# A change to a kernel

A Trainium2 kernel in raw Bass. Each change is traced through the code before it is run; then its result is given, and at the end why.

## The inputs

From the reference program:

~~~python
kernel_name = 'mk_xattn_ffn_d1_seqx_r8_81d914'
~~~

The reference program's inputs, by name, type and shape:

~~~text
x: float32 [8, 56, 128]
ctx_1024: float32 [8, 1500, 128]
mask_BxS_ik0: int32 [8, 56]
L0_xattn_Wq: float32 [128, 1024]
L0_xattn_Wkv: float32 [128, 2048]
L0_xattn_Wout: float32 [1024, 128]
L0_xattn_bout: float32 [128]
L0_ffn_w1: float32 [8, 128, 512]
L0_ffn_b1: float32 [8, 512]
L0_ffn_w2: float32 [8, 512, 128]
L0_ffn_b2: float32 [8, 128]
~~~

## The kernel

This version passes the check below. Parts that the changes do not touch are left out, as marked.

~~~python
from contextlib import ExitStack
import concourse.bass as bass
from concourse import mybir
F32 = mybir.dt.float32
F32R = mybir.dt.float32r
I32 = mybir.dt.int32
ALU = mybir.AluOpType
ACT = mybir.ActivationFunctionType
AX = mybir.AxisListType
HEADS = 16
DIM_HEAD = 64
SCALE = DIM_HEAD ** -0.5
MASK_NEG = 1000000.0
LN_EPS = 1e-5
GELU_CUBIC = 0.044715
GELU_SLOPE = 2.0 * (2.0 / 3.141592653589793) ** 0.5
P = 128
class Batch:
    def __init__(self, i, off):
        self.i, self.off, self.parity = i, off, off % 2
    def at(self, c, k):
        if self.i is None:
            return c * self.off + k
        return self.i * (2 * c) + (c * self.off + k)
    def later(self, n):
        return Batch(self.i, self.off + n)
class Tally:
    def __init__(self, per_round, rounds):
        self.per_round, self.rounds, self.n, self.i, self.start = per_round, rounds, 0, None, 0
    def enter(self, i):
        self.i, self.start = i, self.n
    def leave(self):
        assert self.n - self.start == self.per_round, (self.n - self.start, self.per_round)
        self.i, self.n = None, self.start + self.per_round * self.rounds
    def value(self, n=None):
        n = self.n if n is None else n
        return n if self.i is None else self.i * self.per_round + n
    def add(self):
        self.n += 1
        return self.value()
def wait(eng, sem, value):
    if not isinstance(value, int) or value > 0:
        eng.wait_ge(sem, value)
def xattn_ffn(nc, x_pairs, ctx, ctx_t, mask_q, wq_t, wk_t, wv_t, w_out, b_out, w1, b1_t, w2, b2, out):
    B, N, D = out.shape
    M = ctx.shape[1]
    E, _, FF = w1.shape
    TM = 12
    MT = M // TM
    Q = HEADS * N
    QT = Q // P
    CH = Q // 2
    KM = 3
    MC = M // KM
    PAIRS = B // 2
    ROUNDS = PAIRS - 1
    FT = FF // P
    HP = HEADS // 2
    TOK = 64
    RING = 3
    assert D == P and MT * TM == M and QT * P == Q and MC * KM == M and E == B and TM % RING == 0
    REFINE_AT, ATT_N_AT, CTX_HI_AT, Z_AT = (4, 1), (4, 2), (3, 2), (7, 1)
    CTXT_HI_AT = [(0, 1), (1, 1), (2, 1)]
    MAX_AT = [
# ... lines 65 to 69 left out
    QK_AT = [(0, 2), (1, 0), (1, 1), (1, 2)]
    SUM_AT, Y_AT, ZT_AT, HID_AT, OUT_AT = (3, 0), (5, 1), (8, 0), (8, 2), (11, 2)
    SUM_DRAINED = (3, 2)
    FOLD_AT = [(3, 0), (3, 1), (3, 2), (4, 0)]
    XNT_AT = (4, 1)
    SHIFT_AT = (0, 1)
    SEEDED = TM - 2
    assert all(len(m) == QT * KM and SHIFT_AT < m[0] for m in MAX_AT) and QK_AT[-1] < MAX_AT[1][0]
    FIRST_JOBS = 2 + 2 * QT * KM + 2 + 4
    ROUND_JOBS = 2 * (QT * KM + 2 + 2) + 4 + 4
    with ExitStack() as stack:
        def sb(name, shape, dt=F32):
            return stack.enter_context(nc.sbuf_tensor(name, shape, dt))
        def sem(name):
            return stack.enter_context(nc.semaphore(name))
# ... lines 85 to 101 left out
        att = sb("att", [P, Q])
        log_sum = sb("log_sum", [P, Q])
        inv_sum = sb("inv_sum", [P, Q])
        att_n = sb("att_n", [P, HEADS, P])
# ... lines 106 to 108 left out
        w_vo = sb("w_vo", [P, HEADS, P])
# ... lines 110 to 112 left out
        b2_sb = sb("b2_sb", [P, PAIRS, D])
        bout_sb = sb("bout_sb", [P, D])
        x_tok = sb("x_tok", [P, PAIRS, D])
        xn_tok = sb("xn_tok", [P, PAIRS, D])
        xn_t = sb("xn_t", [P, PAIRS, P])
        stats = sb("stats", [P, PAIRS, 6])
        meanvar = sb("meanvar", [P, PAIRS, 2])
        veps = sb("veps", [P, PAIRS])
        logv = sb("logv", [P, PAIRS])
        rstd0 = sb("rstd0", [P, PAIRS])
        corr = sb("corr", [P, PAIRS])
        rstd = sb("rstd", [P, PAIRS])
        mask_sb = sb("mask_sb", [P, B * QT], I32)
        negpen = sb("negpen", [P, B * QT])
        x1 = sb("x1", [P, D])
        x2 = sb("x2", [P, D])
        z = sb("z", [P, D])
        z_t = sb("z_t", [P, P])
        hid = sb("hid", [P, 2 * FT, TOK])
        hid_u = sb("hid_u", [P, 2 * FT, TOK])
        hid_e = sb("hid_e", [P, 2 * FT, TOK])
        out_sb = sb("out_sb", [P, D])
        ident = sb("ident", [P, P])
# ... lines 136 to 138 left out
        ps_s = stack.enter_context(nc.psum_tensor("ps_s", [P, 2, 2, 512], F32))
        ps_a = stack.enter_context(nc.psum_tensor("ps_a", [P, 2, 512], F32))
        ps_x = stack.enter_context(nc.psum_tensor("ps_x", [P, 2, 512], F32))
        x_in, wvo_in, small_in = sem("x_in"), sem("wvo_in"), sem("small_in")
        wqk_in = [sem("wqk_in_first_half"), sem("wqk_in_second_half")]
        ctxt_in, ctx_in, ffn_in, out_stored = sem("ctxt_in"), sem("ctx_in"), sem("ffn_in"), sem("out_stored")
# ... lines 145 to 153 left out
        job_ready, job_free = sem("job_ready"), sem("job_free")
        inv_ready, att_n_ready = sem("inv_ready"), sem("att_n_ready")
        var_ready, rstd_ready, z_ready = sem("var_ready"), sem("rstd_ready"), sem("z_ready")
        gelu_in_ready, gelu_exp_ready, gelu_ready = sem("gelu_in_ready"), sem("gelu_exp_ready"), sem("gelu_ready")
        gelu_capped, sigmoid_ready = sem("gelu_capped"), sem("sigmoid_ready")
        vec_step, act_step = sem("vec_step"), sem("act_step")
        block = stack.enter_context(nc.Block())
        def half(t):
            return t.rearrange("p (c q) -> p c q", c=2)
        def folded_heads(w, n):
            return w[:, :, :].rearrange("p (j r) d -> p r j d", r=2)[:, n % 2, 4 * (n // 2):4 * (n // 2) + 4, :]
        def queries_of(bank):
            return bank[:, 0:8 * N].rearrange("p (k e n) -> p k e n", k=4, e=2)
        def tokens_of(pair):
            return pair.pick(xn_t).rearrange("p (e n) -> p e n", e=2)[:, :, 0:N]
        def qk_columns(j):
            return qk[:, :, j * 4 * N:(j + 1) * 4 * N].rearrange("p e (k n) -> p k e n", n=N)
        def new_jobs():
            return Tally(ROUND_JOBS, ROUNDS)
        @block.sync
        def _(sp):
# ... lines 175 to 178 left out
            def load_batch(b):
                n = b.at(1, 0)
                wait(sp, ctxt_lo_ready, b.at(KM, 0))
                sp.dma_start(ctxt_raw[:, :], ctx_t[bass.ds(n, 1), :, :].rearrange("a d m -> d (a m)")).then_inc(ctxt_in, 16)
                wait(sp, ctx_lo_ready, b.at(KM, 0))
                sp.dma_start(ctx_raw[0:MT, :, :], ctx[bass.ds(n, 1), :, :].rearrange("a (t p) d -> p (a t) d", t=TM)).then_inc(ctx_in, 16)
            def load_experts(i):
                sp.dma_start(w1_sb[:, :, :], w1[bass.ds(i * 2, 2), :, :].rearrange("e d f -> d e f")).then_inc(ffn_in, 16)
                for e in range(2):
                    sp.dma_start(w2_sb[:, e, :, :], w2[bass.ds(i * 2 + e, 1), :, :].rearrange("a (t p) d -> p (a t) d", p=P)).then_inc(ffn_in, 16)
            def store_pair(i, drained):
                sp.wait_ge(job_free, drained)
                for e in range(2):
                    sp.dma_start(out[bass.ds(i * 2 + e, 1), :, :].rearrange("a n d -> (a n) d"),
                                 out_sb[TOK * e:TOK * e + N, :]).then_inc(out_stored, 16)
                sp.wait_ge(out_stored, 32 * i + 32)
            load_batch(Batch(None, 0))
            sp.dma_start(mask_sb[:, :], mask_q).then_inc(small_in, 16)
            sp.dma_start(b1_sb[:, :], b1_t).then_inc(small_in, 16)
            sp.dma_start(b2_sb[:, :, :], b2).then_inc(small_in, 16)
            sp.dma_start(bout_sb[:, :], b_out).then_inc(small_in, 16)
            sp.dma_start(wvo_raw[:, 0], wv_t).then_inc(wvo_in, 16)
# ... lines 201 to 209 left out
            load_batch(Batch(None, B - 1))
            store_pair(ROUNDS - 1, FIRST_JOBS + ROUNDS * ROUND_JOBS)
            load_experts(ROUNDS)
            store_pair(ROUNDS, FIRST_JOBS + ROUNDS * ROUND_JOBS + 2 + 2 + 2 + 4)
        @block.tensor
        def _(pe):
            jobs = new_jobs()
            def job():
                wait(pe, job_free, jobs.value(jobs.n - 1))
                bank = jobs.n % 2
                jobs.add()
                return ps_x[:, bank, :]
# ... lines 222 to 270 left out
            def probs_ctx(b, t, between=None):
                u = b.parity
                pe.wait_ge(ex_lo_ready, b.at(TM, t + 1))
                if t == 0:
                    pe.wait_ge(ctx_lo_ready, b.at(KM, KM))
                    wait(pe, att_ready, b.at(1, 0))
                terms = [(ctx_hi, ex_hi), (ctx_hi, ex_lo), (ctx_lo, ex_hi)]
                for n, (a, e) in enumerate(terms):
                    if n == 2 and between is not None:
                        between()
                    for c in range(2):
                        mm = nc.tensor.matmul(ps_a[:, c, 0:CH], a[0:MT, u, t, :], e[0:MT, t % RING, c * CH:(c + 1) * CH],
                                              start=(t == 0 and n == 0), stop=(t == TM - 1 and n == 2))
                mm.then_inc(pv_done, 1)
# ... lines 285 to 289 left out
            def sum_jobs(b):
                pe.wait_ge(ex_summed, b.at(TM - 1, TM - 1))
                for c in range(2):
                    nc.tensor.matmul(job()[:, 0:CH], ones[0:MT, :], ex_sum[0:MT, b.parity, c * CH:(c + 1) * CH],
                                     start=True, stop=True).then_inc(job_ready, 1)
            def y_job(pair):
                bank = job()
                pe.wait_ge(att_n_ready, pair.at_pair(1, 2) + 1)
                for h in range(HEADS):
                    mm = nc.tensor.matmul(bank[:, 0:D], att_n[:, h, :], w_vo[:, h, :], start=(h == 0), stop=(h == HEADS - 1))
                mm.then_inc(job_ready, 1)
            zt_drained = [None]
            def zt_job(pair):
                bank = job()
                pe.wait_ge(z_ready, pair.at_pair(1))
                nc.tensor.transpose(bank[:, 0:P], z[:, :], ident[:, :]).then_inc(job_ready, 1)
                zt_drained[0] = jobs.value()
            def hidden_job(pair):
                bank = job()
                pe.wait_ge(job_free, zt_drained[0])
                pe.wait_ge(ffn_in, pair.at_pair(1, 48))
                for e in range(2):
                    for f in range(FT):
                        g = e * FT + f
                        mm = nc.tensor.matmul(bank[:, g * TOK:(g + 1) * TOK], w1_sb[:, e, f * P:(f + 1) * P],
                                              z_t[:, e * TOK:(e + 1) * TOK], start=True, stop=True)
                mm.then_inc(job_ready, 1)
            def out_job(pair):
                bank = job()
                pe.wait_ge(gelu_ready, pair.at_pair(1))
                for e in range(2):
                    for f in range(FT):
                        mm = nc.tensor.matmul(bank[e * TOK:(e + 1) * TOK, 0:D], hid[:, e * FT + f, :], w2_sb[:, e, f, :],
                                              start=(f == 0), stop=(f == FT - 1))
                mm.then_inc(job_ready, 1)
            def iteration(b, prepare=True, pair=None):
                def jobs_at(at):
                    if at == SHIFT_AT:
                        for c in range(2):
                            shift_rows(job()[:, 0:CH], P, c, start=True).then_inc(job_ready, 1)
                    if b.off == 0 and at in FOLD_AT:
                        fold_vo_job(FOLD_AT.index(at))
                    if b.off == 0 and at == XNT_AT:
                        xnt_job(1, PAIRS, 2)
                    if b.off == 1 and at in QK_AT:
                        queries(job(), QK_AT.index(at), tokens_of(Pair(b.i, 1))).then_inc(job_ready, 1)
                    if b.off > 0 and at == SUM_AT:
                        sum_jobs(b.later(-1))
                    if prepare and at in MAX_AT[b.parity]:
                        k, t = divmod(MAX_AT[b.parity].index(at), QT)
                        if t == 0:
                            pe.wait_ge(ctxt_hi_ready, b.later(1).at(KM, k + 1))
                        if (k, t) == (0, 0):
                            pe.wait_ge(qk_hi_ready, b.later(1).at(1, 0))
                        max_job(b.later(1), k, t)
                    if pair is not None:
                        for place, do in ((Y_AT, y_job), (ZT_AT, zt_job), (HID_AT, hidden_job), (OUT_AT, out_job)):
                            if at == place:
                                do(pair)
                for t in range(TM):
                    scores(b, t, lambda: jobs_at((t, 0)))
                    jobs_at((t, 1))
                    if t >= 2:
                        probs_ctx(b, t - 2, lambda: jobs_at((t, 2)))
                    elif b.off > 0:
                        probs_ctx(b.later(-1), TM - 2 + t, lambda: jobs_at((t, 2)))
                    else:
                        jobs_at((t, 2))
# ... lines 358 to 389 left out
                iteration(Batch(i, 2), pair=Pair(i))
            jobs.leave()
            last = Batch(None, B - 1)
            iteration(last, prepare=False)
            for t in range(TM - 2, TM):
                probs_ctx(last, t)
            sum_jobs(last)
            pair = Pair(None, ROUNDS)
            y_job(pair)
            zt_job(pair)
            hidden_job(pair)
            out_job(pair)
        @block.scalar
        def _(act):
# ... lines 404 to 425 left out
            def att_out(b):
                act.wait_ge(pv_done, b.at(TM, TM))
                act.wait_ge(att_n_ready, b.at(1, 1))
                nc.scalar.copy(half(att[:, :]), ps_a[:, :, 0:CH]).then_inc(att_ready, 1)
            def inverse_sums(b):
                act.wait_ge(att_n_ready, b.at(1, 1))
                logs = []
                for c in range(2):
                    n = jobs.n
                    jobs.add()
                    act.wait_ge(job_ready, jobs.value(n + 1))
                    nc.scalar.activation(log_sum[:, c * CH:(c + 1) * CH], ps_x[:, n % 2, 0:CH], ACT.Ln).then_inc(act_step, 1)
                    logs.append(steps.add())
                for c in range(2):
                    cols = slice(c * CH, (c + 1) * CH)
                    act.wait_ge(act_step, logs[c])
                    nc.scalar.activation(inv_sum[:, cols], log_sum[:, cols], ACT.Exp, scale=-1.0).then_inc(inv_ready, 1)
            def inverse_std(first, end, value):
                act.wait_ge(var_ready, value)
                nc.scalar.activation(logv[:, first:end], veps[:, first:end], ACT.Ln).then_inc(act_step, 1)
                act.wait_ge(act_step, steps.add())
                nc.scalar.activation(rstd0[:, first:end], logv[:, first:end], ACT.Exp, scale=-0.5).then_inc(rstd_ready, 1)
            def gelu_exp(pair):
                act.wait_ge(gelu_in_ready, pair.at_pair(1))
                nc.scalar.activation(hid_e[:, :, :], hid_u[:, :, :], ACT.Exp, scale=-GELU_SLOPE).then_inc(gelu_exp_ready, 1)
            def gelu_sigmoid(pair):
                act.wait_ge(gelu_capped, pair.at_pair(1))
                nc.scalar.activation(hid_e[:, :, :], hid_u[:, :, :], ACT.Ln, bias=1.0).then_inc(act_step, 1)
                act.wait_ge(act_step, steps.add())
                nc.scalar.activation(hid_u[:, :, :], hid_e[:, :, :], ACT.Exp, scale=-1.0).then_inc(sigmoid_ready, 1)
            def iteration(b, prepare=True, pair=None):
                for t in range(TM):
                    if t == 0:
                        jobs.n += 2
                    if b.off == 1 and t == QK_AT[-1][0] + 1:
                        jobs.n += len(QK_AT)
                        act.wait_ge(job_free, jobs.value())
                        qk_hi_part(b.later(1))
                    if t == SUM_AT[0] and b.off > 0:
                        jobs.n += sum(at < SUM_AT for at in MAX_AT[b.parity]) if prepare else 0
                        inverse_sums(b.later(-1))
                        jobs.n += sum(at > SUM_AT for at in MAX_AT[b.parity]) if prepare else 0
                        jobs.n += 4 if pair is not None else 0
                    if pair is not None:
                        if t == Y_AT[0] + 1:
                            inverse_std(0, 1, pair.at_pair(3))
                        if t == HID_AT[0] + 2:
                            gelu_exp(pair)
                        if t == HID_AT[0] + 3:
                            gelu_sigmoid(pair)
                    exponentials(b, t)
                    if prepare and b.parity == 0 and t == 0:
                        qk_hi_part(b.later(1))
                    if t == 1 and b.off > 0:
                        att_out(b.later(-1))
                    if t + 2 < TM:
                        seed(b, t + 2)
            def drain_fold(n):
                act.wait_ge(fold_filled, n + 1)
                nc.scalar.copy(folded_heads(w_qk, n), ps_a[:, n % 2, :].rearrange("p (j d) -> p j d", d=P)).then_inc(fold_drained, 1)
            def drain_queries(j):
                act.wait_ge(qk_filled, j + 1)
                src = queries_of(ps_s[:, j // 2, j % 2, :])
                cols = slice(j * 4 * N, (j + 1) * 4 * N)
                nc.scalar.copy(qk_hi[:, 0, cols].rearrange("p (k n) -> p k n", n=N), src[:, :, 0, :])
                nc.scalar.copy(qk_columns(j), src).then_inc(qk_drained, 1)
            nc.scalar.preload_act_table_set("natural_log_exp_and_others")
            inverse_std(0, 1, 1)
            drain_fold(0)
            drain_fold(1)
            inverse_std(1, PAIRS, 2)
            drain_queries(0)
            drain_queries(1)
            drain_fold(2)
# ... lines 500 to 512 left out
            jobs.leave()
            steps.leave()
            last = Batch(None, B - 1)
            iteration(last, prepare=False)
            att_out(last)
            inverse_sums(last)
            pair = Pair(None, ROUNDS)
            inverse_std(0, 1, pair.at_pair(3))
            gelu_exp(pair)
            gelu_sigmoid(pair)
        @block.vector
        def _(dve):
# ... lines 525 to 527 left out
            def step(ins):
                ins.then_inc(vec_step, 1)
                dve.wait_ge(vec_step, steps.add())
            def filled():
                n = jobs.n
                dve.wait_ge(job_ready, jobs.value(n + 1))
                jobs.add()
                return ps_x[:, n % 2, :]
            def lo_part(b, t):
                slot = t % RING
                dve.wait_ge(ex_hi_ready, b.at(TM, t + 1))
                wait(dve, pv_done, b.at(TM, t - RING + 1))
                nc.vector.tensor_tensor(ex_lo[0:MT, slot, :], ex[0:MT, slot, :], ex_hi[0:MT, slot, :].bitcast(F32),
                                        ALU.subtract).then_inc(ex_lo_ready, 1)
            def max_part(k, t):
                nc.vector.tensor_reduce(chunk_max[:, k, t:t + 1], filled()[:, 0:MC], AX.X, ALU.max).then_inc(job_free, 1)
# ... lines 544 to 554 left out
            def ctxt_hi_chunk(b, k):
                dve.wait_ge(ctxt_in, b.at(16, 16))
                nc.vector.tensor_copy(ctxt_hi[:, b.parity, k * MC:(k + 1) * MC], ctxt_raw[:, k * MC:(k + 1) * MC]).then_inc(ctxt_hi_ready, 1)
            def ctx_hi_chunk(b, k):
                dve.wait_ge(ctx_in, b.at(16, 16))
                tiles = slice(k * TM // KM, (k + 1) * TM // KM)
                nc.vector.tensor_copy(ctx_hi[0:MT, b.parity, tiles, :], ctx_raw[0:MT, tiles, :]).then_inc(ctx_hi_ready, 1)
            def drain_sums(b):
                for c in range(2):
                    bank = filled()
                    cols = slice(c * CH, (c + 1) * CH)
                    dve.wait_ge(inv_ready, b.at(2, c + 1))
                    nc.vector.tensor_tensor(log_sum[:, cols], bank[:, 0:CH], inv_sum[:, cols], ALU.mult).then_inc(job_free, 1)
                drained[0] = jobs.value()
            def refine_inverse(b):
                dve.wait_ge(job_free, drained[0])
                step(nc.vector.scalar_tensor_tensor(out=inv_sum[:, :], in0=log_sum[:, :], scalar=2.0, in1=inv_sum[:, :],
                                                    op0=ALU.subtract, op1=ALU.mult, reverse0=True))
            def normalise_att(b):
                dve.wait_ge(att_ready, b.at(1, 1))
                nc.vector.tensor_tensor(att_n[:, :, TOK * b.parity:TOK * b.parity + N],
                                        att[:, :].rearrange("p (h n) -> p h n", n=N),
                                        inv_sum[:, :].rearrange("p (h n) -> p h n", n=N), ALU.mult).then_inc(att_n_ready, 1)
            def refine_rstd(first, end, value):
                c = slice(first, end)
                dve.wait_ge(rstd_ready, value)
                step(nc.vector.tensor_tensor(corr[:, c], veps[:, c], rstd0[:, c], ALU.mult))
                step(nc.vector.tensor_tensor(rstd[:, c], corr[:, c], rstd0[:, c], ALU.mult))
                step(nc.vector.tensor_scalar(corr[:, c], rstd[:, c], -0.5, 1.5, ALU.mult, ALU.add))
                step(nc.vector.tensor_tensor(rstd[:, c], corr[:, c], rstd0[:, c], ALU.mult))
            def residual(pair):
                bank = filled()
                nc.vector.tensor_tensor(x1[:, :], bank[:, 0:D], pair.pick(x_tok), ALU.add).then_inc(job_free, 1)
                dve.wait_ge(job_free, jobs.value())
                step(nc.vector.bn_stats(stats[:, 0, :], x1[:, :]))
                nc.vector.tensor_tensor(x2[:, :], x1[:, :], pair.pick(b2_sb), ALU.add)
                step(nc.vector.bn_aggr(meanvar[:, 0, :], stats[:, 0, :]))
                nc.vector.tensor_scalar(veps[:, 0:1], meanvar[:, 0, 1:2], LN_EPS, None, ALU.add).then_inc(var_ready, 1)
            def normalise(pair):
                refine_rstd(0, 1, pair.at_pair(3))
                nc.vector.tensor_scalar(z[:, :], x1[:, :], meanvar[:, 0, 0:1], rstd[:, 0:1], ALU.subtract, ALU.mult).then_inc(z_ready, 1)
            def z_transposed():
                nc.vector.tensor_copy(z_t[:, :], filled()[:, 0:P]).then_inc(job_free, 1)
            def hidden(pair):
                bank = filled()
                n = 2 * FT
                b1 = b1_sb[:, pair.off * n:(pair.off + 1) * n] if pair.i is None else b1_sb[:, bass.ds(pair.i * n, n)]
                nc.vector.tensor_tensor(hid[:, :, :], bank.rearrange("p (g n) -> p g n", n=TOK),
                                        b1.unsqueeze(2).to_broadcast([P, n, TOK]), ALU.add).then_inc(job_free, 1)
                dve.wait_ge(job_free, jobs.value())
                step(nc.vector.scalar_tensor_tensor(out=hid_e[:, :, :], in0=hid[:, :, :], scalar=GELU_CUBIC, in1=hid[:, :, :],
                                                    op0=ALU.mult, op1=ALU.mult))
                nc.vector.scalar_tensor_tensor(out=hid_u[:, :, :], in0=hid_e[:, :, :], scalar=1.0, in1=hid[:, :, :],
                                               op0=ALU.add, op1=ALU.mult).then_inc(gelu_in_ready, 1)
            def gelu_cap(pair):
                dve.wait_ge(gelu_exp_ready, pair.at_pair(1))
                nc.vector.tensor_scalar(hid_u[:, :, :], hid_e[:, :, :], 2.0 ** 63, None, ALU.min).then_inc(gelu_capped, 1)
            def gelu(pair):
                dve.wait_ge(sigmoid_ready, pair.at_pair(1))
                nc.vector.tensor_tensor(hid[:, :, :], hid[:, :, :], hid_u[:, :, :], ALU.mult).then_inc(gelu_ready, 1)
            def output(pair):
                nc.vector.tensor_tensor(out_sb[:, :], filled()[:, 0:D], x2[:, :], ALU.add).then_inc(job_free, 1)
            def folded(n):
                nc.vector.tensor_copy(folded_heads(w_vo, n), filled().rearrange("p (j d) -> p j d", d=P)).then_inc(job_free, 1)
            def xn_transposed(first, end):
                nc.vector.tensor_copy(xn_t[:, first:end, :].rearrange("p i n -> p (i n)"),
                                      filled()[:, 0:(end - first) * P]).then_inc(job_free, 1)
            def iteration(b, prepare=True, pair=None):
                def drain(at):
                    if at == SHIFT_AT:
                        wait(dve, seeded, b.at(SEEDED, 0))
                        for c in range(2):
                            nc.vector.tensor_copy(shift_row[:, c * CH:(c + 1) * CH], filled()[:, 0:CH]).then_inc(job_free, 1)
                    if b.off == 0 and at in FOLD_AT:
                        folded(FOLD_AT.index(at))
                    if b.off == 0 and at == XNT_AT:
                        xn_transposed(1, PAIRS)
                    if b.off == 1 and at in QK_AT:
                        if at == QK_AT[0]:
                            dve.wait_ge(qk_lo_ready, b.at(2, 2))
                        nc.vector.tensor_copy(qk_columns(QK_AT.index(at)), queries_of(filled())).then_inc(job_free, 1)
                    if b.off > 0 and at == SUM_DRAINED:
                        drain_sums(b.later(-1))
                    if prepare and at in MAX_AT[b.parity]:
                        max_part(*divmod(MAX_AT[b.parity].index(at), QT))
                    if pair is not None:
                        if at == Y_AT:
                            residual(pair)
                        if at == ZT_AT:
                            z_transposed()
                        if at == HID_AT:
                            hidden(pair)
                        if at == OUT_AT:
                            output(pair)
                def between(at):
                    if prepare and at in CTXT_HI_AT:
                        ctxt_hi_chunk(b.later(1), CTXT_HI_AT.index(at))
                    if b.off > 0 and at == REFINE_AT:
                        refine_inverse(b.later(-1))
                    if b.off > 0 and at == ATT_N_AT:
                        normalise_att(b.later(-1))
                    if prepare and at == CTX_HI_AT:
                        for k in range(KM):
                            ctx_hi_chunk(b.later(1), k)
                    if pair is not None and at == Z_AT:
                        normalise(pair)
                    if pair is not None and at == (HID_AT[0] + 2, 1):
                        gelu_cap(pair)
                    if pair is not None and at == (HID_AT[0] + 3, 1):
                        gelu(pair)
                    if prepare and at == (TM - 1, 1):
                        shifts(b.later(1))
                    if b.off == 0 and at == (0, 3):
                        for i in range(PAIRS):
                            nc.vector.tensor_tensor(x_tok[:, i, :], x_tok[:, i, :], bout_sb[:, :], ALU.add)
                for t in range(TM):
                    drain((t, 0))
                    between((t, 0))
                    if t > 0:
                        lo_part(b, t - 1)
                    elif b.off > 0:
                        lo_part(b.later(-1), TM - 1)
                    between((t, 1))
                    drain((t, 1))
                    between((t, 2))
                    drain((t, 2))
                    between((t, 3))
            def statistics(first, end):
# ... lines 683 to 686 left out
                for i in range(first, end):
                    nc.vector.bn_aggr(meanvar[:, i, :], stats[:, i, :]).then_inc(vec_step, 1)
                    steps.add()
                dve.wait_ge(vec_step, steps.value())
                nc.vector.tensor_scalar(veps[:, first:end], meanvar[:, first:end, 1], LN_EPS, None, ALU.add).then_inc(var_ready, 1)
            def norm_x(first, end, value):
                refine_rstd(first, end, value)
                for i in range(first, end):
                    ins = nc.vector.tensor_scalar(xn_tok[:, i, :], x_tok[:, i, :], meanvar[:, i, 0:1], rstd[:, i:i + 1],
                                                  ALU.subtract, ALU.mult)
                ins.then_inc(xn_ready, 1)
# ... lines 698 to 722 left out
            jobs.leave()
            steps.leave()
            last = Batch(None, B - 1)
            iteration(last, prepare=False)
            lo_part(last, TM - 1)
            drain_sums(last)
            refine_inverse(last)
            normalise_att(last)
            pair = Pair(None, ROUNDS)
            residual(pair)
            normalise(pair)
            z_transposed()
            hidden(pair)
            gelu_cap(pair)
            gelu(pair)
# ... lines 738 to 765 left out
            def iteration(b, prepare=True):
                for t in range(TM):
                    if t > 0:
                        add_tile(b, t)
                    if b.off == 0 and t == FOLD_AT[-1][0] + 2:
                        pool.wait_ge(job_free, FIRST_JOBS - 1 - sum(at > FOLD_AT[-1] for at in MAX_AT[0]))
                        nc.gpsimd.memset(att_n[:, :, :], 0.0).then_inc(att_n_ready, 1)
                    late = 2 if b.parity == 1 else 0
                    if prepare and t - late in (1, 2):
                        qk_lo_chunk(b.later(1), t - late - 1)
                    if prepare and 3 <= t - late < 3 + KM:
                        ctxt_lo_chunk(b.later(1), t - late - 3)
                    if prepare and 8 <= t < 8 + KM:
                        ctx_lo_chunk(b.later(1), t - 8)
# ... lines 780 to 792 left out
                iteration(Batch(i, 2))
            iteration(Batch(None, B - 1), prepare=False)
class Pair:
    def __init__(self, i, off=0):
        self.i, self.off = i, off
    def at_pair(self, k, c=1):
        return c * (self.off + k) if self.i is None else self.i * c + c * (self.off + k)
    def pick(self, t):
        return t[:, self.off, :] if self.i is None else t[:, bass.ds(self.i + self.off, 1), :].rearrange("p a d -> p (a d)")
def kernel(x, ctx_1024, mask_BxS_ik0, L0_xattn_Wq, L0_xattn_Wkv, L0_xattn_Wout, L0_xattn_bout,
           L0_ffn_w1, L0_ffn_b1, L0_ffn_w2, L0_ffn_b2):
    import numpy as np
    import concourse.bacc as bacc
    from concourse.bass_utils import run_bass_kernel_spmd
    x, ctx, mask, wq, wkv, wout, bout, w1, b1, w2, b2 = (
        np.asarray(a) for a in (x, ctx_1024, mask_BxS_ik0, L0_xattn_Wq, L0_xattn_Wkv, L0_xattn_Wout, L0_xattn_bout,
                                L0_ffn_w1, L0_ffn_b1, L0_ffn_w2, L0_ffn_b2))
    B, N, D = x.shape
    inner = wq.shape[1]
    tok = 64
    by_pairs = lambda w: w.reshape(inner // P, P, D).transpose(1, 0, 2)
    mask_q = np.tile(mask, (1, HEADS)).reshape(B, -1, P).transpose(2, 0, 1).reshape(P, -1)
    b2_tok = np.zeros((P, B // 2, D), b2.dtype)
    for e in range(2):
        b2_tok[tok * e:tok * e + tok] = b2[e::2][None]
    x_pairs = np.zeros((P, B // 2, D), x.dtype)
    for e in range(2):
        x_pairs[tok * e:tok * e + N] = x[e::2].transpose(1, 0, 2)
    arrays = {
        "x": x_pairs, "ctx": ctx, "ctx_t": ctx.transpose(0, 2, 1), "mask_q": mask_q,
        "wq_t": by_pairs(wq.T), "wk_t": by_pairs(wkv[:, :inner].T), "wv_t": by_pairs(wkv[:, inner:].T), "w_out": by_pairs(wout),
        "b_out": np.broadcast_to(bout[None], (P, D)),
        "w1": w1, "b1_t": b1.reshape(-1, P).T, "w2": w2, "b2": b2_tok,
    }
    arrays = {f"in_{k}": np.ascontiguousarray(a) for k, a in arrays.items()}
    nc = bacc.Bacc("TRN2", target_bir_lowering=False, num_devices=1)
    args = [nc.dram_tensor(k, a.shape, mybir.dt.from_np(a.dtype), kind="ExternalInput").ap() for k, a in arrays.items()]
    out = nc.dram_tensor("out_y", (B, N, D), F32, kind="ExternalOutput").ap()
    xattn_ffn(nc, *args, out)
    r = run_bass_kernel_spmd(nc, [arrays], core_ids=[0])
    return r.results[0]["out_y"]
~~~

## The check

Each version is built for the chip and then run in the instruction-level simulator with its race detector on. The run must end, and the outputs must be finite and agree with the reference within bounds. A version can fail by a data race, a semaphore race, a deadlock, NaN or inf, wrong values, a read of memory that it has not written, or a refusal by the build. The simulator fills memory that was never written with NaN and refuses most reads of bytes that still belong to an earlier tile.

## Change 1, to the kernel above

~~~diff
--- before.py
+++ after.py
@@ -186,12 +186,14 @@
                 sp.dma_start(w1_sb[:, :, :], w1[bass.ds(i * 2, 2), :, :].rearrange("e d f -> d e f")).then_inc(ffn_in, 16)
                 for e in range(2):
                     sp.dma_start(w2_sb[:, e, :, :], w2[bass.ds(i * 2 + e, 1), :, :].rearrange("a (t p) d -> p (a t) d", p=P)).then_inc(ffn_in, 16)
+            def store_batch(i, e):
+                sp.dma_start(out[bass.ds(i * 2 + e, 1), :, :].rearrange("a n d -> (a n) d"),
+                             out_sb[TOK * e:TOK * e + N, :]).then_inc(out_stored, 16)
             def store_pair(i, drained):
                 sp.wait_ge(job_free, drained)
                 for e in range(2):
-                    sp.dma_start(out[bass.ds(i * 2 + e, 1), :, :].rearrange("a n d -> (a n) d"),
-                                 out_sb[TOK * e:TOK * e + N, :]).then_inc(out_stored, 16)
-                sp.wait_ge(out_stored, 32 * i + 32)
+                    store_batch(i, e)
+                sp.wait_ge(out_stored, i * 32 + 32)
             load_batch(Batch(None, 0))
             sp.dma_start(mask_sb[:, :], mask_q).then_inc(small_in, 16)
             sp.dma_start(b1_sb[:, :], b1_t).then_inc(small_in, 16)
@@ -210,7 +212,10 @@
             load_batch(Batch(None, B - 1))
             store_pair(ROUNDS - 1, FIRST_JOBS + ROUNDS * ROUND_JOBS)
             load_experts(ROUNDS)
-            store_pair(ROUNDS, FIRST_JOBS + ROUNDS * ROUND_JOBS + 2 + 2 + 2 + 4)
+            for e, drained in enumerate((2 + 2 + 4, 2 + 2 + 4 + 2 + 4)):
+                sp.wait_ge(job_free, FIRST_JOBS + ROUNDS * ROUND_JOBS + drained)
+                store_batch(ROUNDS, e)
+            sp.wait_ge(out_stored, 32 * PAIRS)
         @block.tensor
         def _(pe):
             jobs = new_jobs()
@@ -294,21 +299,24 @@
                                      start=True, stop=True).then_inc(job_ready, 1)
             def y_job(pair):
                 bank = job()
-                pe.wait_ge(att_n_ready, pair.at_pair(1, 2) + 1)
                 for h in range(HEADS):
-                    mm = nc.tensor.matmul(bank[:, 0:D], att_n[:, h, :], w_vo[:, h, :], start=(h == 0), stop=(h == HEADS - 1))
+                    if h == 0 or h == HP and pair.half == 1:
+                        pe.wait_ge(att_n_ready, (pair.at_pair(1, 2) if pair.half is None else B - 1 + pair.half + h // HP) + 1)
+                    mm = nc.tensor.matmul(bank[pair.tokens(), 0:D], att_n[:, h, pair.tokens()], w_vo[:, h, :],
+                                          start=(h == 0), stop=(h == HEADS - 1))
                 mm.then_inc(job_ready, 1)
             zt_drained = [None]
             def zt_job(pair):
                 bank = job()
                 pe.wait_ge(z_ready, pair.at_pair(1))
-                nc.tensor.transpose(bank[:, 0:P], z[:, :], ident[:, :]).then_inc(job_ready, 1)
+                tokens = pair.tokens()
+                nc.tensor.transpose(bank[:, tokens], z[tokens, :], ident[tokens, tokens]).then_inc(job_ready, 1)
                 zt_drained[0] = jobs.value()
             def hidden_job(pair):
                 bank = job()
                 pe.wait_ge(job_free, zt_drained[0])
                 pe.wait_ge(ffn_in, pair.at_pair(1, 48))
-                for e in range(2):
+                for e in pair.experts():
                     for f in range(FT):
                         g = e * FT + f
                         mm = nc.tensor.matmul(bank[:, g * TOK:(g + 1) * TOK], w1_sb[:, e, f * P:(f + 1) * P],
@@ -317,7 +325,7 @@
             def out_job(pair):
                 bank = job()
                 pe.wait_ge(gelu_ready, pair.at_pair(1))
-                for e in range(2):
+                for e in pair.experts():
                     for f in range(FT):
                         mm = nc.tensor.matmul(bank[e * TOK:(e + 1) * TOK, 0:D], hid[:, e * FT + f, :], w2_sb[:, e, f, :],
                                               start=(f == 0), stop=(f == FT - 1))
@@ -390,11 +398,11 @@
                 iteration(Batch(i, 2), pair=Pair(i))
             jobs.leave()
             last = Batch(None, B - 1)
-            iteration(last, prepare=False)
+            iteration(last, prepare=False, pair=Pair(None, ROUNDS, half=0))
             for t in range(TM - 2, TM):
                 probs_ctx(last, t)
             sum_jobs(last)
-            pair = Pair(None, ROUNDS)
+            pair = Pair(None, ROUNDS, half=1)
             y_job(pair)
             zt_job(pair)
             hidden_job(pair)
@@ -430,29 +438,39 @@
             def inverse_sums(b):
                 act.wait_ge(att_n_ready, b.at(1, 1))
                 logs = []
-                for c in range(2):
+                def logarithm(c):
                     n = jobs.n
                     jobs.add()
                     act.wait_ge(job_ready, jobs.value(n + 1))
                     nc.scalar.activation(log_sum[:, c * CH:(c + 1) * CH], ps_x[:, n % 2, 0:CH], ACT.Ln).then_inc(act_step, 1)
                     logs.append(steps.add())
-                for c in range(2):
+                def inverse(c):
                     cols = slice(c * CH, (c + 1) * CH)
                     act.wait_ge(act_step, logs[c])
                     nc.scalar.activation(inv_sum[:, cols], log_sum[:, cols], ACT.Exp, scale=-1.0).then_inc(inv_ready, 1)
-            def inverse_std(first, end, value):
+                logarithm(0)
+                if b.off == B - 1:
+                    inverse(0)
+                    logarithm(1)
+                else:
+                    logarithm(1)
+                    inverse(0)
+                inverse(1)
+            def inverse_std(rows, first, end, value):
                 act.wait_ge(var_ready, value)
-                nc.scalar.activation(logv[:, first:end], veps[:, first:end], ACT.Ln).then_inc(act_step, 1)
+                nc.scalar.activation(logv[rows, first:end], veps[rows, first:end], ACT.Ln).then_inc(act_step, 1)
                 act.wait_ge(act_step, steps.add())
-                nc.scalar.activation(rstd0[:, first:end], logv[:, first:end], ACT.Exp, scale=-0.5).then_inc(rstd_ready, 1)
+                nc.scalar.activation(rstd0[rows, first:end], logv[rows, first:end], ACT.Exp, scale=-0.5).then_inc(rstd_ready, 1)
             def gelu_exp(pair):
                 act.wait_ge(gelu_in_ready, pair.at_pair(1))
-                nc.scalar.activation(hid_e[:, :, :], hid_u[:, :, :], ACT.Exp, scale=-GELU_SLOPE).then_inc(gelu_exp_ready, 1)
+                g = pair.tokens(2 * FT)
+                nc.scalar.activation(hid_e[:, g, :], hid_u[:, g, :], ACT.Exp, scale=-GELU_SLOPE).then_inc(gelu_exp_ready, 1)
             def gelu_sigmoid(pair):
                 act.wait_ge(gelu_capped, pair.at_pair(1))
-                nc.scalar.activation(hid_e[:, :, :], hid_u[:, :, :], ACT.Ln, bias=1.0).then_inc(act_step, 1)
+                g = pair.tokens(2 * FT)
+                nc.scalar.activation(hid_e[:, g, :], hid_u[:, g, :], ACT.Ln, bias=1.0).then_inc(act_step, 1)
                 act.wait_ge(act_step, steps.add())
-                nc.scalar.activation(hid_u[:, :, :], hid_e[:, :, :], ACT.Exp, scale=-1.0).then_inc(sigmoid_ready, 1)
+                nc.scalar.activation(hid_u[:, g, :], hid_e[:, g, :], ACT.Exp, scale=-1.0).then_inc(sigmoid_ready, 1)
             def iteration(b, prepare=True, pair=None):
                 for t in range(TM):
                     if t == 0:
@@ -468,7 +486,7 @@
                         jobs.n += 4 if pair is not None else 0
                     if pair is not None:
                         if t == Y_AT[0] + 1:
-                            inverse_std(0, 1, pair.at_pair(3))
+                            inverse_std(pair.tokens(), 0, 1, pair.at_pair(3))
                         if t == HID_AT[0] + 2:
                             gelu_exp(pair)
                         if t == HID_AT[0] + 3:
@@ -490,10 +508,10 @@
                 nc.scalar.copy(qk_hi[:, 0, cols].rearrange("p (k n) -> p k n", n=N), src[:, :, 0, :])
                 nc.scalar.copy(qk_columns(j), src).then_inc(qk_drained, 1)
             nc.scalar.preload_act_table_set("natural_log_exp_and_others")
-            inverse_std(0, 1, 1)
+            inverse_std(slice(0, P), 0, 1, 1)
             drain_fold(0)
             drain_fold(1)
-            inverse_std(1, PAIRS, 2)
+            inverse_std(slice(0, P), 1, PAIRS, 2)
             drain_queries(0)
             drain_queries(1)
             drain_fold(2)
@@ -513,11 +531,11 @@
             jobs.leave()
             steps.leave()
             last = Batch(None, B - 1)
-            iteration(last, prepare=False)
+            iteration(last, prepare=False, pair=Pair(None, ROUNDS, half=0))
             att_out(last)
             inverse_sums(last)
-            pair = Pair(None, ROUNDS)
-            inverse_std(0, 1, pair.at_pair(3))
+            pair = Pair(None, ROUNDS, half=1)
+            inverse_std(pair.tokens(), 0, 1, pair.at_pair(3))
             gelu_exp(pair)
             gelu_sigmoid(pair)
         @block.vector
@@ -559,61 +577,69 @@
                 dve.wait_ge(ctx_in, b.at(16, 16))
                 tiles = slice(k * TM // KM, (k + 1) * TM // KM)
                 nc.vector.tensor_copy(ctx_hi[0:MT, b.parity, tiles, :], ctx_raw[0:MT, tiles, :]).then_inc(ctx_hi_ready, 1)
-            def drain_sums(b):
-                for c in range(2):
-                    bank = filled()
-                    cols = slice(c * CH, (c + 1) * CH)
-                    dve.wait_ge(inv_ready, b.at(2, c + 1))
-                    nc.vector.tensor_tensor(log_sum[:, cols], bank[:, 0:CH], inv_sum[:, cols], ALU.mult).then_inc(job_free, 1)
+            def drain_sum(b, c):
+                bank = filled()
+                cols = slice(c * CH, (c + 1) * CH)
+                dve.wait_ge(inv_ready, b.at(2, c + 1))
+                nc.vector.tensor_tensor(log_sum[:, cols], bank[:, 0:CH], inv_sum[:, cols], ALU.mult).then_inc(job_free, 1)
                 drained[0] = jobs.value()
-            def refine_inverse(b):
+            def refine_inverse(first=0, end=HEADS):
+                cols = slice(first * N, end * N)
                 dve.wait_ge(job_free, drained[0])
-                step(nc.vector.scalar_tensor_tensor(out=inv_sum[:, :], in0=log_sum[:, :], scalar=2.0, in1=inv_sum[:, :],
+                step(nc.vector.scalar_tensor_tensor(out=inv_sum[:, cols], in0=log_sum[:, cols], scalar=2.0, in1=inv_sum[:, cols],
                                                     op0=ALU.subtract, op1=ALU.mult, reverse0=True))
-            def normalise_att(b):
+            def normalise_att(b, first=0, end=HEADS):
+                cols = slice(first * N, end * N)
                 dve.wait_ge(att_ready, b.at(1, 1))
-                nc.vector.tensor_tensor(att_n[:, :, TOK * b.parity:TOK * b.parity + N],
-                                        att[:, :].rearrange("p (h n) -> p h n", n=N),
-                                        inv_sum[:, :].rearrange("p (h n) -> p h n", n=N), ALU.mult).then_inc(att_n_ready, 1)
-            def refine_rstd(first, end, value):
+                nc.vector.tensor_tensor(att_n[:, first:end, TOK * b.parity:TOK * b.parity + N],
+                                        att[:, cols].rearrange("p (h n) -> p h n", n=N),
+                                        inv_sum[:, cols].rearrange("p (h n) -> p h n", n=N), ALU.mult).then_inc(att_n_ready, 1)
+            def refine_rstd(rows, first, end, value):
                 c = slice(first, end)
                 dve.wait_ge(rstd_ready, value)
-                step(nc.vector.tensor_tensor(corr[:, c], veps[:, c], rstd0[:, c], ALU.mult))
-                step(nc.vector.tensor_tensor(rstd[:, c], corr[:, c], rstd0[:, c], ALU.mult))
-                step(nc.vector.tensor_scalar(corr[:, c], rstd[:, c], -0.5, 1.5, ALU.mult, ALU.add))
-                step(nc.vector.tensor_tensor(rstd[:, c], corr[:, c], rstd0[:, c], ALU.mult))
+                step(nc.vector.tensor_tensor(corr[rows, c], veps[rows, c], rstd0[rows, c], ALU.mult))
+                step(nc.vector.tensor_tensor(rstd[rows, c], corr[rows, c], rstd0[rows, c], ALU.mult))
+                step(nc.vector.tensor_scalar(corr[rows, c], rstd[rows, c], -0.5, 1.5, ALU.mult, ALU.add))
+                step(nc.vector.tensor_tensor(rstd[rows, c], corr[rows, c], rstd0[rows, c], ALU.mult))
             def residual(pair):
+                r = pair.tokens()
                 bank = filled()
-                nc.vector.tensor_tensor(x1[:, :], bank[:, 0:D], pair.pick(x_tok), ALU.add).then_inc(job_free, 1)
+                nc.vector.tensor_tensor(x1[r, :], bank[r, 0:D], pair.pick(x_tok)[r], ALU.add).then_inc(job_free, 1)
                 dve.wait_ge(job_free, jobs.value())
-                step(nc.vector.bn_stats(stats[:, 0, :], x1[:, :]))
-                nc.vector.tensor_tensor(x2[:, :], x1[:, :], pair.pick(b2_sb), ALU.add)
-                step(nc.vector.bn_aggr(meanvar[:, 0, :], stats[:, 0, :]))
-                nc.vector.tensor_scalar(veps[:, 0:1], meanvar[:, 0, 1:2], LN_EPS, None, ALU.add).then_inc(var_ready, 1)
+                step(nc.vector.bn_stats(stats[r, 0, :], x1[r, :]))
+                nc.vector.tensor_tensor(x2[r, :], x1[r, :], pair.pick(b2_sb)[r], ALU.add)
+                step(nc.vector.bn_aggr(meanvar[r, 0, :], stats[r, 0, :]))
+                nc.vector.tensor_scalar(veps[r, 0:1], meanvar[r, 0, 1:2], LN_EPS, None, ALU.add).then_inc(var_ready, 1)
             def normalise(pair):
-                refine_rstd(0, 1, pair.at_pair(3))
-                nc.vector.tensor_scalar(z[:, :], x1[:, :], meanvar[:, 0, 0:1], rstd[:, 0:1], ALU.subtract, ALU.mult).then_inc(z_ready, 1)
-            def z_transposed():
-                nc.vector.tensor_copy(z_t[:, :], filled()[:, 0:P]).then_inc(job_free, 1)
+                r = pair.tokens()
+                refine_rstd(r, 0, 1, pair.at_pair(3))
+                nc.vector.tensor_scalar(z[r, :], x1[r, :], meanvar[r, 0, 0:1], rstd[r, 0:1], ALU.subtract, ALU.mult).then_inc(z_ready, 1)
+            def z_transposed(pair):
+                r = pair.tokens()
+                nc.vector.tensor_copy(z_t[:, r], filled()[:, r]).then_inc(job_free, 1)
             def hidden(pair):
-                bank = filled()
+                bank = filled().rearrange("p (g n) -> p g n", n=TOK)
                 n = 2 * FT
+                g = pair.tokens(n)
                 b1 = b1_sb[:, pair.off * n:(pair.off + 1) * n] if pair.i is None else b1_sb[:, bass.ds(pair.i * n, n)]
-                nc.vector.tensor_tensor(hid[:, :, :], bank.rearrange("p (g n) -> p g n", n=TOK),
-                                        b1.unsqueeze(2).to_broadcast([P, n, TOK]), ALU.add).then_inc(job_free, 1)
+                nc.vector.tensor_tensor(hid[:, g, :], bank[:, g, :], b1.unsqueeze(2).to_broadcast([P, n, TOK])[:, g, :],
+                                        ALU.add).then_inc(job_free, 1)
                 dve.wait_ge(job_free, jobs.value())
-                step(nc.vector.scalar_tensor_tensor(out=hid_e[:, :, :], in0=hid[:, :, :], scalar=GELU_CUBIC, in1=hid[:, :, :],
+                step(nc.vector.scalar_tensor_tensor(out=hid_e[:, g, :], in0=hid[:, g, :], scalar=GELU_CUBIC, in1=hid[:, g, :],
                                                     op0=ALU.mult, op1=ALU.mult))
-                nc.vector.scalar_tensor_tensor(out=hid_u[:, :, :], in0=hid_e[:, :, :], scalar=1.0, in1=hid[:, :, :],
+                nc.vector.scalar_tensor_tensor(out=hid_u[:, g, :], in0=hid_e[:, g, :], scalar=1.0, in1=hid[:, g, :],
                                                op0=ALU.add, op1=ALU.mult).then_inc(gelu_in_ready, 1)
             def gelu_cap(pair):
                 dve.wait_ge(gelu_exp_ready, pair.at_pair(1))
-                nc.vector.tensor_scalar(hid_u[:, :, :], hid_e[:, :, :], 2.0 ** 63, None, ALU.min).then_inc(gelu_capped, 1)
+                g = pair.tokens(2 * FT)
+                nc.vector.tensor_scalar(hid_u[:, g, :], hid_e[:, g, :], 2.0 ** 63, None, ALU.min).then_inc(gelu_capped, 1)
             def gelu(pair):
                 dve.wait_ge(sigmoid_ready, pair.at_pair(1))
-                nc.vector.tensor_tensor(hid[:, :, :], hid[:, :, :], hid_u[:, :, :], ALU.mult).then_inc(gelu_ready, 1)
+                g = pair.tokens(2 * FT)
+                nc.vector.tensor_tensor(hid[:, g, :], hid[:, g, :], hid_u[:, g, :], ALU.mult).then_inc(gelu_ready, 1)
             def output(pair):
-                nc.vector.tensor_tensor(out_sb[:, :], filled()[:, 0:D], x2[:, :], ALU.add).then_inc(job_free, 1)
+                r = pair.tokens()
+                nc.vector.tensor_tensor(out_sb[r, :], filled()[r, 0:D], x2[r, :], ALU.add).then_inc(job_free, 1)
             def folded(n):
                 nc.vector.tensor_copy(folded_heads(w_vo, n), filled().rearrange("p (j d) -> p j d", d=P)).then_inc(job_free, 1)
             def xn_transposed(first, end):
@@ -634,14 +660,15 @@
                             dve.wait_ge(qk_lo_ready, b.at(2, 2))
                         nc.vector.tensor_copy(qk_columns(QK_AT.index(at)), queries_of(filled())).then_inc(job_free, 1)
                     if b.off > 0 and at == SUM_DRAINED:
-                        drain_sums(b.later(-1))
+                        for c in range(2):
+                            drain_sum(b.later(-1), c)
                     if prepare and at in MAX_AT[b.parity]:
                         max_part(*divmod(MAX_AT[b.parity].index(at), QT))
                     if pair is not None:
                         if at == Y_AT:
                             residual(pair)
                         if at == ZT_AT:
-                            z_transposed()
+                            z_transposed(pair)
                         if at == HID_AT:
                             hidden(pair)
                         if at == OUT_AT:
@@ -650,7 +677,7 @@
                     if prepare and at in CTXT_HI_AT:
                         ctxt_hi_chunk(b.later(1), CTXT_HI_AT.index(at))
                     if b.off > 0 and at == REFINE_AT:
-                        refine_inverse(b.later(-1))
+                        refine_inverse()
                     if b.off > 0 and at == ATT_N_AT:
                         normalise_att(b.later(-1))
                     if prepare and at == CTX_HI_AT:
@@ -690,7 +717,7 @@
                 dve.wait_ge(vec_step, steps.value())
                 nc.vector.tensor_scalar(veps[:, first:end], meanvar[:, first:end, 1], LN_EPS, None, ALU.add).then_inc(var_ready, 1)
             def norm_x(first, end, value):
-                refine_rstd(first, end, value)
+                refine_rstd(slice(0, P), first, end, value)
                 for i in range(first, end):
                     ins = nc.vector.tensor_scalar(xn_tok[:, i, :], x_tok[:, i, :], meanvar[:, i, 0:1], rstd[:, i:i + 1],
                                                   ALU.subtract, ALU.mult)
@@ -723,15 +750,16 @@
             jobs.leave()
             steps.leave()
             last = Batch(None, B - 1)
-            iteration(last, prepare=False)
+            iteration(last, prepare=False, pair=Pair(None, ROUNDS, half=0))
             lo_part(last, TM - 1)
-            drain_sums(last)
-            refine_inverse(last)
-            normalise_att(last)
-            pair = Pair(None, ROUNDS)
+            for c in range(2):
+                drain_sum(last, c)
+                refine_inverse(c * HP, (c + 1) * HP)
+                normalise_att(last, c * HP, (c + 1) * HP)
+            pair = Pair(None, ROUNDS, half=1)
             residual(pair)
             normalise(pair)
-            z_transposed()
+            z_transposed(pair)
             hidden(pair)
             gelu_cap(pair)
             gelu(pair)
@@ -793,12 +821,17 @@
                 iteration(Batch(i, 2))
             iteration(Batch(None, B - 1), prepare=False)
 class Pair:
-    def __init__(self, i, off=0):
-        self.i, self.off = i, off
+    def __init__(self, i, off=0, half=None):
+        self.i, self.off, self.half = i, off, half
     def at_pair(self, k, c=1):
-        return c * (self.off + k) if self.i is None else self.i * c + c * (self.off + k)
+        later = 1 if self.half == 1 and c == 1 else 0
+        return c * (self.off + k) + later if self.i is None else self.i * c + c * (self.off + k)
     def pick(self, t):
         return t[:, self.off, :] if self.i is None else t[:, bass.ds(self.i + self.off, 1), :].rearrange("p a d -> p (a d)")
+    def tokens(self, width=P):
+        return slice(0, width) if self.half is None else slice(self.half * width // 2, (self.half + 1) * width // 2)
+    def experts(self):
+        return (0, 1) if self.half is None else (self.half,)
 def kernel(x, ctx_1024, mask_BxS_ik0, L0_xattn_Wq, L0_xattn_Wkv, L0_xattn_Wout, L0_xattn_bout,
            L0_ffn_w1, L0_ffn_b1, L0_ffn_w2, L0_ffn_b2):
     import numpy as np
~~~

### Trace

1. Hunks in order.
- SP: `store_batch` is factored out; `32 * i + 32` becomes `i * 32 + 32`; the last pair is stored per batch at job counts +8 and +14, then `out_stored` is waited to `32 * PAIRS`.
- PE: `y_job`, `zt_job`, `hidden_job` and `out_job` take `pair.tokens()` / `pair.experts()`. `y_job` gets one or two `att_n_ready` waits. The last iteration carries half 0 and the tail carries half 1.
- ACT: `inverse_sums` interleaves Ln and Exp for `b.off == B - 1`; `inverse_std` takes rows; the gelu functions take a group slice.
- DVE: `drain_sum(b, c)`, `refine_inverse(first, end)` and `normalise_att(b, first, end)` are split. Residual, statistics and gelu use row or group slices. The last iteration and tail change.
- `Pair`: adds `half`, the `later` term, `tokens` and `experts`.

2. Job numbering in the last iteration. Let J = FIRST_JOBS + ROUNDS * ROUND_JOBS. PE with `prepare=False` issues shift J+0,1 at (0,1); sums J+2,3 at (3,0); y J+4 at (5,1); zt J+5 at (8,0); hidden J+6 at (8,2); out J+7 at (11,2). The tail is sums J+8,9 and y, zt, hidden, out J+10..13. DVE drains shift, sums at (3,2), then y, zt, hidden, out in the same order, then two sums and four jobs. ACT: `jobs.n += 2` gives J+2, `inverse_sums` consumes J+2,3, `jobs.n += 4` gives J+8, so `inverse_sums(last)` reads J+8 and J+9. All three engines agree, and so do the bank parities.

3. SP thresholds: `2 + 2 + 4` = 8 is met when J+7 is drained, which is `output` of half 0. 8+2+4 = 14 is met after J+13. `out_stored` stands at 32*ROUNDS after `store_pair(ROUNDS - 1, …)`; two more stores make 32*PAIRS, and only the full sum is waited on, so no wait can be met by partial increments of two DMAs.

4. Does half 0's `output` overwrite `out_sb` while pair ROUNDS-1 is still being stored? DVE has no wait on `out_stored`. SP waits for `out_stored` inside `store_pair`, then issues `load_experts(ROUNDS)`. `hidden_job` waits `ffn_in` for `pair.at_pair(1, 48)` = 48*(ROUNDS+1), since `later` is 0 for c=48. J+6 therefore follows the store, and `output` drains J+7. The same chain protects `w1_sb` and `w2_sb`, because SP issues the load only after job_free reaches J. The half 0 store reads rows 0..N-1 while half 1 writes rows 64..127: disjoint.

5. `att_n_ready`: the memset gives 1, and batch b's normalise brings it to b+2.
- Half 0: B-1+0+0+1 = B, reached by batch B-2 at (4,2), before the y job at (5,1).
- Half 1: h=0 waits B+1, h=8 waits B+2; the two `normalise_att(last, …)` calls make exactly those.

Heads 0..7 are read while DVE writes heads 8..15, at offsets from 8*128 elements on: disjoint. Half 0 reads columns 0..63 and batch B-1 writes from 64. `att_out(last)` and `inverse_sums(last)` wait for B, as the old count did.

6. Other counters. z_ready: loop pairs give ROUNDS, half 0 waits and makes ROUNDS+1, half 1 ROUNDS+2 through `later`. var_ready and rstd_ready: two initial ones plus ROUNDS, then `at_pair(3)` = ROUNDS+3 and ROUNDS+4. The four gelu semaphores follow the z_ready count. Half 1's `ffn_in` wait stays at 48*PAIRS, which is right since both experts were loaded together.

7. The interleave in `inverse_sums`. ACT: Ln(0) reads bank of J+8, waits `logs[0]`, Exp(0) raises inv_ready to 2(B-1)+1, Ln(1) reads bank of J+9. DVE `drain_sum(last, 0)` waits that value and reads bank of J+8. Could ACT and DVE meet in one bank? J+8 and J+9 lie in different banks, and Ln(0) is complete before inv_ready rises. The Trainium skill's PSUM page makes collisions a matter of bank and quadrant, so this overlap is clean. DVE then writes `log_sum` and `inv_sum` columns 0..CH-1 while ACT writes CH..2CH-1; `(0*N, HP*N)` = (0, 8N) equals CH exactly.

8. Does J+10 enter a bank still being read? `job()` waits job_free J+9, so J+8 is drained; J+10 takes J+8's bank while DVE reads J+9's. PE stalls at h=0 and h=8, but sum job J+9 was issued before, so DVE and ACT can proceed. `refine_inverse` waits `drained[0]`, J+9 on the first trip and J+10 on the second, each equal to its own drain. No cycle.

9. Schedule of half 0 in the last iteration. DVE residual (5,1) gives var_ready; ACT `inverse_std` at t=6; DVE normalise (7,1); PE zt (8,0); DVE drain (8,0); PE hidden (8,2); DVE hidden (8,2); ACT exp at t=10; DVE cap (10,1); ACT sigmoid at t=11; DVE gelu (11,1); PE out (11,2); DVE output (11,2). Each wait points backwards. `lo_part(b, 9)` at t=10 needs ACT's exponentials of t=9, already past. `scores`, `exponentials` and `seed` are left out and unchanged by the diff.

10. Reuse between pair ROUNDS-1 and half 0, now one iteration apart. `hid` was read by out job J-1, which `output` waited for through job_ready before half 0's `hidden` writes it. `x2` and `x1` are DVE only, and DVE's own waits on `job_free`, in `hidden` for `x1` and in `residual` for `x2`, cover their last reads. `z` was read by the old transpose, drained long before. ACT's last uses of `hid_e` and `hid_u` end with sigmoid_ready, which DVE waited for; DVE's own last read of `hid_u`, in `gelu`, raises gelu_ready, which out job J-1 waited for, and `output` waited for that job. `z_t` was read by the old hidden job, also drained.

11. Operands. y: lhsT `att_n[:, h, 64:128]`, M=64, out partitions 64..127; `start` at h=0 clears only those quadrants of the bank, and nothing else is open there. Transpose: `z[64:128, :]` against `ident[64:128, 64:128]`, K=64, both from partition 64, a diagonal identity block; out [128, 64] at columns 64..127. The skill's tensor page allows start partitions 0/32/64/96. DVE operands in a half all start at 0 or all at 64, so no differing quadrants arise. `pair.pick(x_tok)[r]` slices only the partition dim of a [P, D] view. `hid[:, g, :]` with g = e*FT..(e+1)*FT matches `g = e * FT + f` on PE, and the b1 broadcast is sliced alike.

12. Are unwritten bytes read? Half 0's residual reads bank rows 0..63 only, all written by M=64 matmuls; columns N..63 of `att_n` are the memset zeros. Hidden reads only its expert's groups; `z_t[:, r]` is written just before. `stats`, `veps`, `logv`, `rstd0` are written and read on the same rows.

13. Loop path, half None: `tokens()` gives slice(0, P), `tokens(2*FT)` the whole range, `experts()` (0, 1); the y wait appears once with the old value. `b.off == B - 1` is false for offsets 0, 1 and B-2. Every printed caller of the changed signatures is updated.

14. Weighing: no fault was met. The riskiest new access is half 0's write of `out_sb[0:64]` against the previous pair's store, closed by `pe.wait_ge(ffn_in, pair.at_pair(1, 48))` after SP's `out_stored` wait. Next is the partial-row transpose with a block at partition 64, which is legal. The forecast is a pass.

Verdict before the run: it passes the check (chance of passing: 88 in 100).

### Result

The version passed the check.

## Why change 1 passed

A near version deadlocked:

~~~text
DeadlockException: Deadlock detected!
simulate(): machine quiescent with 30 timeline(s) still parked — deadlock:
  core 0 I-1593: parked on SemWait { wait: SyncWait { sync_type: semaphore, id: 107, ant_name: Some("ffn_in"), wait_mode: sem_ge_imm, wait_value: Some(193), wait_reg: None }, receive_overhead_ns: 29 }
  core 0 I-164: parked on SemWait { wait: SyncWait { sync_type: semaphore, id: 132, ant_name: Some("job_free"), wait_mode: sem_ge_imm, wait_value: Some(238), wait_reg: None }, receive_overhead_ns: 0 }
[cut]
~~~

From that version to this one:

~~~diff
--- before.py
+++ after.py
@@ -825,5 +825,5 @@
         self.i, self.off, self.half = i, off, half
     def at_pair(self, k, c=1):
-        later = 1 if self.half == 1 else 0
+        later = 1 if self.half == 1 and c == 1 else 0
         return c * (self.off + k) + later if self.i is None else self.i * c + c * (self.off + k)
     def pick(self, t):
~~~

The riskiest spot is the helper `at_pair`, which now serves semaphores that count in two ways. The half 1 pair needs one more increment of `z_ready`, `var_ready`, `rstd_ready` and the gelu semaphores, because the last pair now runs as two halves. `ffn_in` gets no such extra increment: `load_experts` runs once per pair and adds 3 × 16 = 48, covering both experts.

The line that separates the two is `later = 1 if self.half == 1 and c == 1 else 0`. `hidden_job` waits for `pair.at_pair(1, 48)`, so c is 48 and `later` stays 0.

The near version lacked `and c == 1`. Its message shows a wait on `ffn_in` for 193, which is 48 × 4 + 1; that makes PAIRS 4, and four loads give only 192. The other printed wait, `job_free` at 238, is likely SP's second store wait. The count expression J + 14 equals 56 + 24·QT + 14, which is 238 for QT = 7. That drain comes after the hidden job that PE could not start, so SP stays parked too.

The deciding rule, that a wait above all possible increments never ends, follows from the code's counts and is confirmed by the message. In the passing version the wait is 192, which is reached.

The trace in hindsight. The forecast was right. Step 6 decided it: "Half 1's `ffn_in` wait stays at 48*PAIRS", recounted as 192, against 193 in the near version. Steps 2, 3 and 5 also recount: J + 8 and J + 14 (232 and 238), and `att_n_ready` at B, B+1 and B+2. Step 13's offsets 0, 1 and B-2 are those that `inverse_sums(b.later(-1))` receives: the printed `Batch(i, 2)` gives 1 and the last iteration gives B-2, and with B = 8 neither equals B - 1. Step 9 leans on `scores`, `exponentials` and `seed`, whose lines are left out. The result settles that doubt for the simulator only; the chip is not run.

To carry over. When a pair is split into halves and a shared helper computes its wait values, recount for each semaphore whether its increments were split too; a load still made once per pair must keep its old total.
